# A change to a kernel

A Trainium2 kernel in Tile. Each change is traced through the code before it is run; then its result is given, and at the end why.

## The inputs

From the reference program:

~~~python
kernel_name = 'mk_cond_resid_d2_seqx_r2_c85c95'
~~~

The reference program's inputs, by name, type and shape:

~~~text
x: float32 [8, 512, 512]
cond_1024: float32 [8, 512]
L0_cond_base_layer: float32 [512, 512]
L0_cond_w1: float32 [512, 512]
L0_cond_b1: float32 [512]
L0_cond_w2: float32 [512, 8192]
L0_cond_b2: float32 [8192]
L0_cond_ln_g: float32 [512]
L0_cond_ln_b: float32 [512]
L1_cond_router_W: float32 [1024, 8]
L1_cond_router_bias: float32 [8]
L1_cond_w1: float32 [512, 1024]
L1_cond_w3: float32 [512, 1024]
L1_cond_w2: float32 [1024, 512]
L1_cond_W1e: float32 [8, 512, 512]
L1_cond_W2e: float32 [8, 512, 512]
~~~

## The kernel

This version passes the check below.

~~~python
from contextlib import ExitStack
import concourse.bass as bass
import concourse.tile as tile
from concourse import mybir
from concourse.masks import make_identity
from concourse._compat import with_exitstack
F32 = mybir.dt.float32
F16 = mybir.dt.float16
I32 = mybir.dt.int32
U32 = mybir.dt.uint32
AF = mybir.ActivationFunctionType
ALU = mybir.AluOpType
AX = mybir.AxisListType
P = 128
D = 512
NB = 8
NT = 32
NE = 8
HS = 1024
RANK = 8
NSLOT = 71
NFULL = 64
WHERE = 8
NST = 5
PRE = (0, 5, 3, 4, 1)
POST = (2, 6, 7)
LN_EPS = 1e-5
SX = 16.0
SBASE = 16.0
SXA = 64.0
SH = 64.0
SW = 1024.0
SZ = 4.0
SG = 0.25
PASSES = ((0, 0), (0, 1), (1, 0))
@with_exitstack
def cond_resid_kernel(
    ctx: ExitStack,
    tc: tile.TileContext,
    x: bass.AP,
    cond: bass.AP,
    base_layer: bass.AP,
    c_w1: bass.AP,
    c_b1: bass.AP,
    c_w2: bass.AP,
    c_b2: bass.AP,
    ln_g: bass.AP,
    ln_b: bass.AP,
    router_W: bass.AP,
    router_bias: bass.AP,
    s_w1: bass.AP,
    s_w3: bass.AP,
    s_w2: bass.AP,
    W1e: bass.AP,
    W2e: bass.AP,
    out: bass.AP,
):
    nc = tc.nc
    PSUM = bass.MemoryType.PSUM
    xf = x.flatten_outer_dims()
    cst = ctx.enter_context(tc.tile_pool(name="cst", bufs=1, side="left"))
    big = ctx.enter_context(tc.tile_pool(name="big", bufs=1, side="left"))
    dram = ctx.enter_context(tc.tile_pool(name="dram", bufs=1, space=bass.MemoryType.DRAM))
    ps = ctx.enter_context(tc.tile_pool(name="ps", bufs=1, space=PSUM))
    x2d = dram.tile([NT * P, 2 * D], F16, name="x2d")
    bd = dram.tile([NB * 4 * P, D], F32, name="bd")
    yd = dram.tile([NSLOT * P, D], F32, name="yd")
    def bank(tag, bufs, name, shape=(P, 512), dtype=F32):
        return ps.tile(list(shape), dtype, tag=tag, bufs=bufs, name=name)
    def split(hi, lo, src, scale, lo_engine=None):
        nc.scalar.activation(hi, src, AF.Copy, scale=scale)
        (lo_engine or nc.vector).scalar_tensor_tensor(lo, src, scale, hi, op0=ALU.mult, op1=ALU.subtract)
    identF = cst.tile([P, P], F32, name="identF")
    make_identity(nc, identF)
    bias8 = cst.tile([P, NE], F32, name="bias8")
    s_all = cst.tile([P, NT, NE], F32, name="s_all")
    r16 = cst.tile([P, 4, 16], F16, name="r16")
    tb = cst.tile([P, NB, NE], F32, name="tb")
    sl = cst.tile([P, 2, NT], U32, name="sl")
    gate = cst.tile([P, 2, NT], F32, name="gate")
    ids = cst.tile([P, NSLOT], U32, name="ids")
    eidx = cst.tile([1, NSLOT + 1], I32, name="eidx")
    xt = big.tile([P, NB, 4, 2, 4, P], F16, name="xt")
    ws1 = big.tile([P, 2, 4, HS], F16, name="ws1")
    ws3 = big.tile([P, 2, 4, HS], F16, name="ws3")
    ws2 = big.tile([P, 2, 8, D], F16, name="ws2")
    wk = ctx.enter_context(tc.tile_pool(name="wk", bufs=1, side="left", reuse_waits="tile"))
    w2e = xt.rearrange("p e t h c m -> p e (t h c m)").rearrange("p e (h c o) -> p e h c o", h=2, c=4)
    room = [w[:, h].rearrange("p c n -> p (c n)")[:, k * 2048 : (k + 1) * 2048] for w in (ws1, ws3) for h in range(2) for k in range(2)]
    w2st, w2hl = room[:NST], [v.rearrange("p (h w) -> p h w", h=2) for v in room[NST:]]
    w2st = [v.bitcast(F32) for v in w2st]
    ws2v = ws2.rearrange("p a f o -> p (a f o)")
    xbp = ws2v[:, 0 : NB * 4 * P].rearrange("p (b c m) -> p b c m", b=NB, c=4)
    y0a = ws2v[:, 4096:8192].bitcast(F32).rearrange("p (t o) -> p t o", t=4)
    def transposed(dst, src):
        nc.sync.dma_start_transpose(dst, src)
    def stile(tag, bufs, name, shape=(P, D), dtype=F32):
        return wk.tile(list(shape), dtype, tag=tag, bufs=bufs, name=name)
    def shared_blocks(blocks):
        prev = None
        def second(lo, hi):
            b, f, a, py, _ = prev
            for t in range(lo, hi):
                for i, (ha, hw) in enumerate(PASSES):
                    nc.tensor.matmul(
                        py[t],
                        a[:, ha, t * P : (t + 1) * P],
                        ws2[:, hw, f, :],
                        start=(f == 0 and i == 0),
                        stop=(f == 7 and i == 2),
                    )
        def finished():
            b, f, _, py, finish = prev
            if f == 7:
                for t in range(4):
                    finish(b, t, py[t])
        py = None
        for b, xsrc, finish in blocks:
            for f in range(8):
                pp = []
                for i, w in enumerate((ws1, ws3)):
                    pp.append(bank(("p1", "p3")[i], 1, f"pp{b}_{f}_{i}"))
                    n = 0
                    for c in range(4):
                        for hw, hx in PASSES:
                            nc.tensor.matmul(
                                pp[i],
                                w[:, hw, c, f * P : (f + 1) * P],
                                xsrc[:, :, hx, c, :],
                                start=(n == 0),
                                stop=(n == 11),
                            )
                            n += 1
                    yield b, f, i
                s = stile("s", 2, f"s{b}_{f}")
                nc.scalar.activation(s, pp[0], AF.Silu, scale=1.0 / SW)
                mark["dve"] = nc.vector.tensor_tensor(s, pp[1], s, op=ALU.mult)
                a = stile("aT", 2, f"a{b}_{f}", (P, 2, D), F16)
                split(a[:, 0, :], a[:, 1, :], s, SG / SW)
                if prev is not None:
                    second(0, 2)
                    yield b, f, 2
                    second(2, 4)
                    finished()
                    yield b, f, 3
                if f == 0:
                    py = [bank("py", 4, f"py{b}_{t}") for t in range(4)]
                prev = (b, f, a, py, finish)
        yield None
        second(0, 4)
        finished()
    mark = {}
    KS = 1.0 / (SG * SW * 3.0)
    spot = cst.tile([P, 1], F32, name="spot")
    def warm_table(func):
        nc.scalar.activation(spot, identF[:, 0:1], func)
    rest = {}
    def preload(b, t):
        if t < 4 and b != PRE[-1]:
            rest[b, t] = wtile("xg", 3, f"rest{b}_{t}", (P, 2 * D), F16)
            r0 = b * 512 + t * P
            nc.sync.dma_start(rest[b, t], x2d[r0 : r0 + P, :])
    def finish_pre(b, t, py):
        r0 = b * 512 + t * P
        acc = stile("fx", 3, f"facc{b}_{t}")
        if b == PRE[-1]:
            if t % 2:
                nc.scalar.activation(acc, py, AF.Copy, scale=KS)
            else:
                nc.vector.tensor_scalar_mul(acc, py, KS)
        else:
            xh = rest.pop((b, t))
            nc.vector.scalar_tensor_tensor(acc, py, KS, xh[:, 0:D], op0=ALU.mult, op1=ALU.add)
            nc.vector.tensor_tensor(acc, acc, xh[:, D : 2 * D], op=ALU.add)
            preload(b, t + 2)
        nc.sync.dma_start(bd[r0 : r0 + P, :], acc)
    with ExitStack() as c12:
        p12 = c12.enter_context(tc.tile_pool(name="p12", bufs=1, side="right", reuse_waits="tile"))
        identH = p12.tile([P, P], F16, name="identH")
        nc.vector.tensor_copy(identH, identF)
        y0r = p12.tile([P, 2, 4, D], F32, name="y0r")
        def y0_of(b, t):
            if b == 0:
                return y0a[:, t, :]
            if b < 3:
                return y0r[:, b - 1, t, :]
            return early(b + 3)[:, t, :]
        b1sb = p12.tile([P, 4], F32, name="b1sb")
        rwsb = p12.tile([P, 8, NE], F32, name="rwsb")
        b2sb = p12.tile([P, 2, 4, RANK], F32, name="b2sb")
        bw = p12.tile([P, 2, 4, D], F16, name="bw")
        def early(b):
            v = xt[:, b].rearrange("p t h c m -> p (t h c m)").bitcast(F32)
            return v.rearrange("p (c o) -> p c o", c=4)
        def base_weights(c):
            st = early(5)[:, c, :]
            nc.sync.dma_start(st, base_layer[c * P : (c + 1) * P, :])
            d = st[:, c * P : (c + 1) * P]
            nc.vector.scalar_tensor_tensor(d, identF, 2.0, d, op0=ALU.mult, op1=ALU.add)
            split(bw[:, 0, c, :], bw[:, 1, c, :], st, SBASE)
        def x_load(b, h):
            xs = p12.tile([P, 2, D], F32, tag="stg", bufs=4, name=f"xs{b}_{h}")
            r0 = b * 512 + h * 256
            nc.sync.dma_start(xs, xf[r0 : r0 + 256, :].rearrange("(t p) c -> p t c", p=P))
            return xs
        def x_turn(b, t, xs):
            pt = bank(("tr", "rs")[t % 2], 1, f"xp{b}_{t}", (P, 4, P))
            for c in range(4):
                nc.tensor.transpose(pt[:, c, :], xs[:, c * P : (c + 1) * P], identF)
            split(xt[:, b, t, 0], xt[:, b, t, 1], pt, SX)
        def x_block(b):
            for h in range(2):
                xs = x_load(b, h)
                for i in range(2):
                    x_turn(b, 2 * h + i, xs[:, i, :])
        def base_mm(po, b, t, stop):
            n = 0
            for c in range(4):
                for hx, hb in PASSES:
                    nc.tensor.matmul(
                        po,
                        xt[:, b, t, hx, c, :],
                        bw[:, hb, c, :],
                        start=(n == 0),
                        stop=(stop and n == 11),
                    )
                    n += 1
        def base_block(b):
            for t in range(4):
                po = bank(("p1", "p3")[t % 2], 1, f"pb{b}_{t}")
                base_mm(po, b, t, True)
                nc.scalar.activation(y0_of(b, t), po, AF.Copy, scale=1.0 / (SX * SBASE))
        ones8 = p12.tile([NB, P], F32, name="ones8")
        nc.vector.memset(ones8, 1.0)
        opening = c12.enter_context(ExitStack())
        opening.enter_context(
            tc.manual_schedule(engines={mybir.EngineType.DVE, mybir.EngineType.Activation})
        )
        cond_sb = p12.tile([NB, D], F32, tag="x2", bufs=2, name="cond_sb")
        gb = w2hl[-1][:NB].rearrange("p h w -> p (h w)").bitcast(F32).rearrange("p (a d) -> p a d", a=2)
        warm_table(AF.Sqrt)
        for t in range(4):
            xs = p12.tile([P, D], F32, tag="stg", bufs=4, name=f"xs0_{t}")
            nc.sync.dma_start(xs, xf[t * P : (t + 1) * P, :])
            base_weights(t)
            if t == 0:
                nc.sync.dma_start(cond_sb, cond)
                nc.sync.dma_start(gb[:, 0, :], ln_g[None, :].to_broadcast([NB, D]))
                nc.sync.dma_start(gb[:, 1, :], ln_b[None, :].to_broadcast([NB, D]))
            x_turn(0, t, xs)
            if t == 2:
                cT = p12.tile([P, 2, 4, NB], F32, name="cT")
                pct = bank("py", 4, "pct", (P, 2, 4, NB))
                for i, src in enumerate((ae, cond_sb)):
                    for c in range(4):
                        nc.tensor.transpose(pct[:, i, c, :], src[:, c * P : (c + 1) * P], identF[:NB, :NB])
                nc.vector.tensor_copy(cT, pct)
            if t == 1:
                stats = p12.tile([NB, 6], F32, name="stats")
                nc.vector.bn_stats(stats, cond_sb)
                mv = p12.tile([NB, 2], F32, name="mv")
                nc.vector.bn_aggr(mv, stats)
                ve = p12.tile([NB, 1], F32, name="ve")
                nc.vector.tensor_scalar_add(ve, mv[:, 1:2], LN_EPS)
                rec = p12.tile([NB, 1], F32, name="rec")
                nc.vector.reciprocal(rec, ve)
                rs0 = p12.tile([NB, 1], F32, name="rs0")
                nc.scalar.activation(rs0, rec, AF.Sqrt)
                warm_table(AF.Gelu)
                tn = p12.tile([NB, 1], F32, name="tn")
                nc.vector.tensor_mul(tn, rs0, rs0)
                nc.vector.tensor_mul(tn, tn, ve)
                nc.vector.tensor_scalar(tn, tn, -0.5, 1.5, op0=ALU.mult, op1=ALU.add)
                rs = p12.tile([NB, 1], F32, name="rs")
                nc.vector.tensor_mul(rs, rs0, tn)
                ae = p12.tile([NB, D], F32, tag="x2", bufs=2, name="ae")
                nc.vector.tensor_scalar(ae, cond_sb, mv[:, 0:1], rs, op0=ALU.subtract, op1=ALU.mult)
                nc.vector.tensor_mul(ae, ae, gb[:, 0, :])
                nc.vector.tensor_add(ae, ae, gb[:, 1, :])
        w1st = early(7)
        for h in range(2):
            nc.sync.dma_start(
                w1st[:, 2 * h : 2 * h + 2, :],
                c_w1[h * 256 : (h + 1) * 256, :].rearrange("(c p) j -> p c j", p=P),
            )
        with nc.allow_non_contiguous_dma(reason="small vectors"):
            nc.sync.dma_start(b1sb, c_b1.rearrange("(c p) -> p c", p=P))
        pht = bank("py", 4, "pht", (P, 4, NB))
        for j in range(4):
            for c in range(4):
                nc.tensor.matmul(
                    pht[:, j, :],
                    w1st[:, c, j * P : (j + 1) * P],
                    cT[:, 0, c, :],
                    start=(c == 0),
                    stop=(c == 3),
                )
        hF = p12.tile([P, 4, NB], F32, name="hF")
        opening.close()
        for j in range(4):
            nc.scalar.activation(hF[:, j, :], pht[:, j, :], AF.Gelu, bias=b1sb[:, j : j + 1])
        h16 = p12.tile([P, 4, 16], F16, name="h16")
        split(h16[:, :, 0:8], h16[:, :, 8:16], hF, SH)
        x_block(1)
        with nc.allow_non_contiguous_dma(reason="small vectors"):
            nc.sync.dma_start(rwsb, router_W.rearrange("(c p) e -> p c e", p=P))
            nc.sync.dma_start(b2sb, c_b2.rearrange("(a c p r) -> p a c r", a=2, p=P, r=RANK))
        nc.sync.dma_start(bias8, router_bias[None, :].to_broadcast([P, NE]))
        split(r16[:, :, 0:8], r16[:, :, 8:16], rwsb[:, 0:4, :], SW)
        ptl = bank("py", 4, "ptl", (NB, NE))
        for c in range(4):
            nc.tensor.matmul(
                ptl, cT[:, 1, c, :], rwsb[:, 4 + c, :], start=(c == 0), stop=(c == 3)
            )
        tl = p12.tile([NB, NE], F32, name="tl")
        nc.vector.tensor_copy(tl, ptl)
        tld = p12.tile([NB, NB, NE], F32, name="tld")
        nc.vector.tensor_tensor(
            tld,
            tl[:, None, :].to_broadcast([NB, NB, NE]),
            identF[:NB, :NB, None].to_broadcast([NB, NB, NE]),
            op=ALU.mult,
        )
        ptb = bank("py", 4, "ptb", (P, NB, NE))
        nc.tensor.matmul(ptb, ones8, tld, start=True, stop=True)
        nc.vector.tensor_copy(tb, ptb)
        pxw = [bank("py", 4, f"pxw{a}", (P, 4, RANK, 16)) for a in range(2)]
        xab = [p12.tile([P, 4 * RANK, NB], F32, tag="sz", bufs=6, name=f"xab{a}") for a in range(2)]
        xap = p12.tile([P, NB, 4, 64], F16, name="xap")
        nc.gpsimd.memset(xap.rearrange("p b c m -> p (b c m)").bitcast(F32), 0.0)
        nc.gpsimd.memset(xbp.rearrange("p b c m -> p (b c m)").bitcast(F32), 0.0)
        zero = xbp.rearrange("p b c m -> p (b c m)").bitcast(F32).rearrange("p (n o) -> p n o", o=D)
        for i in range(NFULL, NSLOT, 4):
            n = min(4, NSLOT - i)
            nc.sync.dma_start(
                yd[i * P : (i + n) * P, :].rearrange("(n p) o -> p n o", p=P), zero[:, :n, :]
            )
        xbt = p12.tile([P, NB, D], F16, name="xbt")
        def w2_piece(n):
            a, ch, kc = n // 16, (n // 4) % 4, n % 4
            st, wh = w2st[n % NST], w2hl[n % (8 - NST)]
            c0 = a * 4096 + ch * 1024
            nc.sync.dma_start(st, c_w2[kc * P : (kc + 1) * P, c0 : c0 + 1024])
            split(wh[:, 0, :], wh[:, 1, :], st, SW)
            for r in range(RANK):
                for hw in range(2):
                    nc.tensor.matmul(
                        pxw[a][:, ch, r, :],
                        wh[:, hw, :].rearrange("p (d r) -> p r d", r=RANK)[:, r, :],
                        h16[:, kc, :],
                        start=(ch == 0 and kc == 0 and r == 0 and hw == 0),
                        stop=(ch == 3 and kc == 3 and r == RANK - 1 and hw == 1),
                        skip_group_check=True,
                    )
        def w2_end(a):
            xr = p12.tile([P, 4 * RANK, NB], F32, tag="x2", bufs=2, name=f"xr{a}")
            nc.vector.tensor_reduce(
                xr, pxw[a].rearrange("p c r (h b) -> p (c r) b h", h=2), AX.X, ALU.add
            )
            nc.vector.scalar_tensor_tensor(
                xab[a],
                xr,
                1.0 / (SH * SW),
                b2sb[:, a].rearrange("p c r -> p (c r)")[:, :, None].to_broadcast([P, 4 * RANK, NB]),
                op0=ALU.mult,
                op1=ALU.add,
            )
            v = xab[a].rearrange("p (c r) b -> p b c r", c=4)
            dst = (xap, xbp)[a]
            hi = dst[:, :, :, 0:8]
            nc.scalar.activation(hi, v, AF.Copy, scale=SXA)
            lo = dst[:, :, :, 8:16] if a == 0 else dst[:, :, :, 16:24]
            for c in range(4):
                nc.vector.scalar_tensor_tensor(
                    lo[:, :, c], v[:, :, c], SXA, hi[:, :, c], op0=ALU.mult, op1=ALU.subtract
                )
            if a == 0:
                for g in (16, 32):
                    nc.vector.tensor_copy(dst[:, :, :, g : g + 16], dst[:, :, :, 0:16])
            else:
                for g in (8, 32, 40):
                    nc.vector.tensor_copy(dst[:, :, :, g : g + 8], hi)
                nc.vector.tensor_copy(dst[:, :, :, 24:32], lo)
                nc.vector.tensor_copy(dst[:, :, :, 64:128], dst[:, :, :, 0:64])
                for b in range(NB):
                    pt = bank(("tr", "rs")[b % 2], 1, f"xbtp{b}", (P, 4, P), F16)
                    for c in range(4):
                        nc.tensor.transpose(pt[:, c, :], xbp[:, b, c, :], identH)
                    nc.vector.tensor_copy(xbt[:, b, :], pt.rearrange("p c o -> p (c o)"))
        szs = {}
        def lowrank_z(b, tag="py", bufs=4):
            pz = bank(tag, bufs, f"pz{b}")
            for c in range(4):
                for hx in range(2):
                    nc.tensor.matmul(
                        pz[64 * hx : 64 * hx + 64, :],
                        xap[:, b, c, :],
                        xt[:, b, :, hx, c, :],
                        start=(c == 0),
                        stop=(c == 3),
                    )
            szs[b] = sz = p12.tile([P, 512], F16, tag="sz", bufs=6, name=f"sz{b}")
            k = SZ / (SX * SXA)
            nc.scalar.activation(sz, pz, AF.Copy, scale=k)
            for lo in (32, 96):
                v = slice(lo, lo + 32)
                nc.vector.scalar_tensor_tensor(
                    sz[v, :], pz[v, :], k, sz[v, :], op0=ALU.mult, op1=ALU.subtract
                )
        for b in range(5):
            if b:
                x_block(b + 1)
            for n in range(8 * b - 1 if b else 0, 8 * b + 7):
                if n < 32:
                    w2_piece(n)
                    if n == 15:
                        w2_end(0)
                    if n == 31:
                        w2_end(1)
            base_block(b)
        lowrank_z(0)
        lowrank_z(5)
        def x2_tile(b, t, fused, tag="tr", po=None):
            if po is None:
                po = bank(tag, 1, f"pl{b}_{t}")
                if fused:
                    base_mm(po, b, t, False)
            nc.tensor.matmul(po, szs[b][:, t * P : (t + 1) * P], xbt[:, b, :], start=not fused, stop=True)
            xh = p12.tile([P, 2, D], F16, tag="x2h", bufs=3, name=f"x2h{b}_{t}")
            if fused:
                split(xh[:, 0, :], xh[:, 1, :], po, 1.0 / (SX * SBASE))
            else:
                x2 = p12.tile([P, D], F32, tag="x2", bufs=2, name=f"x2_{b}_{t}")
                nc.vector.scalar_tensor_tensor(
                    x2, po, 1.0 / (SZ * SXA), y0_of(b, t), op0=ALU.mult, op1=ALU.add
                )
                split(xh[:, 0, :], xh[:, 1, :], x2, 1.0)
            r0 = b * 512 + t * P
            xh = xh.rearrange("p h c -> p (h c)")
            transposed(xt[:, b, t].rearrange("p h c m -> p (h c) m"), xh)
            nc.sync.dma_start(x2d[r0 : r0 + P, :], xh)
        def scores(b, t):
            for c in range(4):
                for hx in range(2):
                    nc.tensor.matmul(
                        prt[:, b, t, :],
                        xt[:, b, t, hx, c, :],
                        r16[:, c, :],
                        start=(c == 0 and hx == 0),
                        stop=(c == 3 and hx == 1),
                    )
            if t == 3:
                lg = s_all[:, 4 * b : 4 * b + 4, :]
                nc.vector.tensor_reduce(
                    lg, prt[:, b].rearrange("p t (h e) -> p t e h", h=2), AX.X, ALU.add
                )
                nc.vector.scalar_tensor_tensor(
                    lg,
                    lg,
                    1.0 / SW,
                    tb[:, b : b + 1, :].to_broadcast([P, 4, NE]),
                    op0=ALU.mult,
                    op1=ALU.add,
                )
        def x_late(b, t):
            xs = p12.tile([P, D], F32, tag="stg", bufs=4, name=f"xs{b}_{t}")
            r0 = b * 512 + t * P
            nc.sync.dma_start(xs, xf[r0 : r0 + P, :])
            xh = p12.tile([P, 2, D], F16, tag="x2h", bufs=3, name=f"xh{b}_{t}")
            split(xh[:, 0, :], xh[:, 1, :], xs, SX)
            transposed(
                xt[:, b, t].rearrange("p h c m -> p (h c) m"), xh.rearrange("p h c -> p (h c)")
            )
        def load_shared(n):
            st = p12.tile([P, 1024], F32, tag="stg", bufs=4, name=f"wst{n}")
            if n < 8:
                w, dst, c = (s_w1, ws1, n) if n < 4 else (s_w3, ws3, n - 4)
                nc.sync.dma_start(st, w[c * P : (c + 1) * P, :])
                split(dst[:, 0, c, :], dst[:, 1, c, :], st, SW)
            else:
                f = 2 * (n - 8)
                sv = st.rearrange("p (f o) -> p f o", f=2)
                nc.sync.dma_start(
                    sv, s_w2[f * P : (f + 2) * P, :].rearrange("(f p) o -> p f o", p=P)
                )
                split(ws2[:, 0, f : f + 2, :], ws2[:, 1, f : f + 2, :], sv, SW)
        pls = [bank("py", 4, f"pl5_{t}") for t in range(2)]
        for t in range(2):
            base_mm(pls[t], 5, t, False)
        ctx.enter_context(tc.manual_schedule(engines={mybir.EngineType.PE}))
        for t in range(4):
            x2_tile(0, t, False, ("tr", "rs", "p1", "p3")[t])
        for n in range(12):
            load_shared(n)
        pls += [bank("py", 4, f"pl5_{t}") for t in range(2, 4)]
        for t in range(2, 4):
            base_mm(pls[t], 5, t, False)
        for t in range(4):
            x2_tile(5, t, True, po=pls[t])
        for b, tag in ((3, "tr"), (4, "rs"), (1, "p3"), (2, "tr")):
            lowrank_z(b, tag, 1)
        prt = bank("rs", 1, "prt", (P, NB, 4, 16))
        steps = []
        for b, fused in ((3, False), (4, False), (1, False), (2, False), (6, True), (7, True)):
            if fused:
                steps.append((lowrank_z, b, "tr", 1))
            steps += [(x2_tile, b, t, fused) for t in range(4)]
        late = [(x_late, b, t) for b in (6, 7) for t in range(4)]
        waiting = [(b, t) for b in (0, 5) for t in range(4)]
        fresh = []
        flow = shared_blocks([(b, xt[:, b], finish_pre) for b in PRE])
        for b, f, place in flow:
            if place == 0 and f > 0 or (f, place) == (0, 1) or f == 7:
                for w in waiting:
                    scores(*w)
                waiting, fresh = fresh, []
            if steps:
                step, *args = steps.pop(0)
                step(*args)
                if step is x2_tile:
                    fresh.append(args[:2])
            if len(steps) <= 17 and late:
                step, *args = late.pop(0)
                step(*args)
            if (f, place) == (7, 3):
                break
        for w in waiting + fresh:
            scores(*w)
    p3 = ctx.enter_context(tc.tile_pool(name="p3", bufs=1, side="right", reuse_waits="tile"))
    w1t = p3.tile([P, NE, 2, 4, D], F16, name="w1t")
    w1v = w1t.rearrange("p e h c o -> p e (h c o)")
    def wtile(tag, bufs, name, shape=(P, D), dtype=F32):
        return p3.tile(list(shape), dtype, tag=tag, bufs=bufs, name=name)
    def dispatch():
        spare = w1v[:, 6:8].rearrange("p e n -> p (e n)")
        A, B = (
            spare[:, n : n + 1024].bitcast(F32).rearrange("p (a n) -> p a n", a=2)
            for n in (5120, 6144)
        )
        C = spare[:, 7168:8192].rearrange("p (a n) -> p a n", a=4)
        made = [0]
        def scratch(n, dtype, c=w1v[:, 3]):
            k = n * (1 if dtype == F16 else 2)
            made[0] += k
            v = c[:, made[0] - k : made[0]]
            return v if dtype == F16 else v.bitcast(dtype)
        iotaI, tokI = scratch(P, I32), scratch(NT, I32)
        iotaF, tokF, iotaH = scratch(P, F32), scratch(NT, F32), scratch(P, F16)
        ones, tri = scratch(P, F16), scratch(P, F16)
        idf = scratch(2 * NT, F32).rearrange("p (t k) -> p t k", k=2)
        d8 = scratch(6 * NE, F32).rearrange("p (i e) -> p i e", e=NE)
        n8 = scratch(NE, I32)
        nc.gpsimd.iota(iotaI, pattern=[[1, P]], base=0, channel_multiplier=0)
        nc.gpsimd.iota(tokI, pattern=[[P, NT]], base=-2048, channel_multiplier=1)
        nc.vector.tensor_copy(iotaF, iotaI)
        nc.vector.tensor_copy(iotaH, iotaI)
        nc.vector.tensor_copy(tokF, tokI)
        nc.vector.memset(ones, 1.0)
        nc.gpsimd.affine_select(
            out=tri,
            in_=ones,
            compare_op=ALU.is_gt,
            fill=0.0,
            base=0,
            pattern=[[1, P]],
            channel_multiplier=-1,
        )
        cn, sc = A[:, 0, :], A[:, 1, :]
        slm, tmp = B[:, 0, :], B[:, 1, :]
        nc.scalar.activation(s_all, s_all, AF.Sigmoid)
        sel = A[:, 0, :].rearrange("p (t e) -> p t e", e=NE)
        nc.vector.tensor_tensor(
            sel, s_all, bias8[:, None, :].to_broadcast([P, NT, NE]), op=ALU.add
        )
        mx = A[:, 1, :].rearrange("p (t e) -> p t e", e=NE)
        ix = B[:, 0, :].rearrange("p (t e) -> p t e", e=NE).bitcast(U32)
        for t in range(NT):
            nc.vector.max(mx[:, t, :], sel[:, t, :])
            nc.vector.max_index(ix[:, t, :], mx[:, t, :], sel[:, t, :])
            if t % 8 == 7:
                yield
        nc.vector.tensor_copy(idf, ix[:, :, 0:2])
        te = lambda a: a.rearrange("p (t e) -> p t e", e=NE)
        et = lambda a: a.rearrange("p (e t) -> p e t", t=NT)
        for k in range(2):
            nc.vector.tensor_tensor(
                te(C[:, k, :]),
                iotaF[:, None, 0:NE].to_broadcast([P, NT, NE]),
                idf[:, :, k : k + 1].to_broadcast([P, NT, NE]),
                op=ALU.is_equal,
            )
        nc.vector.tensor_add(C[:, 2, :], C[:, 0, :], C[:, 1, :])
        for _ in range(4):
            yield
        pd = bank("tr", 1, "pd", (P, 2, 256))
        nc.tensor.matmul(pd[:, 0, :], tri, C[:, 2, :], start=True, stop=True)
        nc.tensor.matmul(pd[:, 1, :], ones, C[:, 2, :], start=True, stop=True)
        nc.vector.tensor_copy(et(cn), te(pd[:, 1, :]).rearrange("p t e -> p e t"))
        nc.vector.tensor_tensor_scan(sc, cn, cn, 0.0, op0=ALU.add, op1=ALU.max)
        yield
        send, ne, nt, tinc, adj = (d8[:, i, :] for i in range(5))
        nc.vector.tensor_copy(send, et(sc)[:, :, NT - 1])
        nc.vector.tensor_copy(ne[:, 0:1], send[:, 0:1])
        nc.vector.tensor_tensor(ne[:, 1:], send[:, 1:], send[:, : NE - 1], op=ALU.subtract)
        nc.vector.tensor_scalar_add(n8, ne, 127.0)
        nc.vector.tensor_single_scalar(n8, n8, 7, op=ALU.logical_shift_right)
        nc.vector.tensor_copy(nt, n8)
        nc.vector.tensor_tensor_scan(tinc, nt, nt, 0.0, op0=ALU.add, op1=ALU.max)
        nc.vector.tensor_tensor(adj, tinc, nt, op=ALU.subtract)
        nc.vector.scalar_tensor_tensor(adj, adj, 128.0, ne, op0=ALU.mult, op1=ALU.add)
        nc.vector.tensor_tensor(adj, adj, send, op=ALU.subtract)
        yield
        nc.vector.tensor_tensor(sc, sc, cn, op=ALU.subtract)
        nc.vector.tensor_tensor(
            et(sc), et(sc), adj[:, :, None].to_broadcast([P, NE, NT]), op=ALU.add
        )
        nc.vector.tensor_tensor(
            te(slm), te(pd[:, 0, :]), et(sc).rearrange("p e t -> p t e"), op=ALU.add
        )
        yield
        E = A.rearrange("p a (n k t) -> p (a n) k t", k=2, t=NT)
        slf, sk = E[:, 0], E[:, 1]
        qrf, den = E[:, 2:4], E[:, 4:6].rearrange("p a b t -> p (a b) t")
        qr = E[:, 6:8].bitcast(U32)
        for k in range(2):
            nc.vector.tensor_tensor(tmp, slm, C[:, k, :], op=ALU.mult)
            nc.vector.tensor_reduce(slf[:, k, :], te(tmp), AX.X, ALU.add)
        yield
        nc.vector.tensor_copy(sl, slf)
        nc.vector.tensor_single_scalar(qr[:, 0], sl, 7, op=ALU.logical_shift_right)
        nc.vector.tensor_single_scalar(qr[:, 1], sl, 127, op=ALU.bitwise_and)
        nc.vector.tensor_copy(qrf, qr)
        cmp = (
            B[0:1].rearrange("p a b -> p (a b)").bitcast(F16)[:, : NSLOT * NE]
        ).rearrange("p (j e) -> p j e", e=NE)
        nc.vector.tensor_tensor(
            cmp,
            iotaF[0:1, 0:NSLOT, None].to_broadcast([1, NSLOT, NE]),
            tinc[0:1, None, :].to_broadcast([1, NSLOT, NE]),
            op=ALU.is_ge,
        )
        ef = C[0:1, 3, :].bitcast(F32)[:, :NSLOT]
        nc.vector.tensor_reduce(ef, cmp, AX.X, ALU.add)
        nc.vector.tensor_scalar_min(eidx[:, :NSLOT], ef, float(NE - 1))
        nc.vector.tensor_copy(eidx[:, NSLOT:], tinc[0:1, NE - 1 : NE])
        yield
        rt = w1v[:, 4:6].rearrange("p e (n m) -> p (e n) m", m=P)
        qt = spare[:, : 2 * NT * NSLOT]
        qt = qt.rearrange("p (n j) -> p n j", j=NSLOT)
        H = NT // 4
        for k in range(2):
            for i in range(4):
                n0, ts = k * NT + i * H, slice(i * H, (i + 1) * H)
                nc.vector.tensor_tensor(
                    rt[:, n0 : n0 + H],
                    iotaH[:, None, :].to_broadcast([P, H, P]),
                    qrf[:, 1, k, ts, None].to_broadcast([P, H, P]),
                    op=ALU.is_equal,
                )
                yield
                q = qt[:, n0 : n0 + H]
                nc.vector.tensor_tensor(
                    q,
                    iotaH[:, None, :NSLOT].to_broadcast([P, H, NSLOT]),
                    qrf[:, 0, k, ts, None].to_broadcast([P, H, NSLOT]),
                    op=ALU.is_equal,
                )
                nc.vector.tensor_tensor(
                    q, q, tokF[:, ts, None].to_broadcast([P, H, NSLOT]), op=ALU.mult
                )
                yield
        for k in range(2):
            nc.vector.tensor_tensor(
                tmp, s_all.rearrange("p t e -> p (t e)"), C[:, k, :], op=ALU.mult
            )
            nc.vector.tensor_reduce(sk[:, k, :], te(tmp), AX.X, ALU.add)
        yield
        nc.vector.tensor_add(den[:, 0], sk[:, 0], sk[:, 1])
        nc.vector.tensor_scalar_add(den[:, 1], den[:, 0], 1e-9)
        nc.vector.reciprocal(den[:, 2], den[:, 1])
        nc.vector.tensor_single_scalar(den[:, 1], den[:, 0], 1e-9, op=ALU.is_gt)
        nc.vector.tensor_scalar(den[:, 3], den[:, 1], -0.5, 0.5, op0=ALU.mult, op1=ALU.add)
        nc.vector.tensor_mul(den[:, 2], den[:, 2], den[:, 1])
        for k in range(2):
            nc.vector.tensor_mul(gate[:, k, :], sk[:, k, :], den[:, 2])
            nc.vector.tensor_add(gate[:, k, :], gate[:, k, :], den[:, 3])
        nc.vector.tensor_scalar_mul(gate, gate, 1.0 / 3.0)
        for _ in range(6):
            yield
        pa = bank("tr", 1, "pa", (P, NSLOT))
        for n in range(2 * NT):
            nc.tensor.matmul(pa, rt[:, n], qt[:, n], start=(n == 0), stop=(n == 2 * NT - 1))
        nc.vector.tensor_scalar_add(ids, pa, 2048.0)
    def load_expert(src, dst, e, c):
        st = wtile("hT", 4, f"est{e}_{c}")
        nc.sync.dma_start(st, src[e, c * P : (c + 1) * P, :])
        split(dst[:, e, 0, c, :], dst[:, e, 1, c, :], st, SW)
    xgs, xts = {}, {}
    def gather(xg, j):
        nc.gpsimd.indirect_dma_start(
            out=xg,
            out_offset=None,
            in_=x2d,
            in_offset=bass.IndirectOffsetOnAxis(ap=ids[:, j : j + 1], axis=0),
        )
    def ex_gather(j):
        xgs[j] = wtile("xg", 3, f"xg{j}", (P, 2 * D), F16)
        gather(xgs[j], j)
    def ex_turn(j, xT):
        xts[j] = xT
        transposed(xT.rearrange("p h c m -> p (h c) m"), xgs.pop(j))
    sort = dispatch()
    loads = [(W1e, w1t, e, c) for e in range(3) for c in range(4)]
    loads += [(W2e, w2e, e, c) for e in POST for c in range(4)]
    tail = [(W1e, w1t, e, c) for e in range(3, NE) for c in range(4)]
    preload(PRE[0], 0)
    preload(PRE[0], 1)
    for at in flow:
        if at is None:
            break
        b, f, place = at
        if (b, f, place) == (PRE[-1], 7, 2):
            warm_table(AF.Gelu)
        if (b, f, place) == (PRE[-1], 6, 3):
            for j in range(2):
                ex_gather(j)
            ex_turn(0, wtile("hT", 4, "xgt0", (P, 2, 4, P), F16))
        if (f, place) == (7, 0):
            for t in range(2):
                preload(b, t)
        if next(sort, 0) == 0:
            loads += tail
            tail = []
        if f == 1 and place == 0 and b != PRE[0]:
            done = PRE[PRE.index(b) - 1]
            loads += [(W2e, w2e, done, c) for c in range(4)]
        if place in (1, 3) and loads:
            load_expert(*loads.pop(0))
    assert not tail
    loads += [(W2e, w2e, PRE[-1], c) for c in range(4)]
    while loads:
        load_expert(*loads.pop(0))
    def ex_mm(po, lhs, w, ev):
        n = 0
        for c in range(4):
            for hx, hw in PASSES:
                nc.tensor.matmul(
                    po,
                    lhs[:, hx, c, :],
                    w[:, bass.ds(ev, 1), hw, c, :].rearrange("p a o -> p (a o)"),
                    start=(n == 0),
                    stop=(n == 11),
                )
                n += 1
    LAG = 2
    hts, evs = {}, {}
    def ex_up(j, po, xT, g, hh, hT):
        evs[j] = nc.tensor.value_load(eidx[0:1, j : j + 1], min_val=0, max_val=NE - 1)
        ex_mm(po, xT, w1t, evs[j])
        nc.scalar.activation(g, po, AF.Gelu, scale=1.0 / SW)
        split(hh[:, 0, :], hh[:, 1, :], g, 1.0)
        transposed(hT.rearrange("p h c m -> p (h c) m"), hh.rearrange("p h c -> p (h c)"))
    def ex_down(i, po, hT, y):
        ex_mm(po, hT, w2e, evs.pop(i))
        nc.scalar.activation(y, po, AF.Copy, scale=1.0 / SW)
        nc.sync.dma_start(yd[i * P : (i + 1) * P, :], y)
    def ex_first(j):
        ph = bank(("p1", "p3")[j % 2], 1, f"ph{j}")
        g = stile("s", 2, f"g{j}")
        hh = stile("fx", 3, f"hh{j}", (P, 2, D), F16)
        hts[j] = wtile("hT", 4, f"ht{j}", (P, 2, 4, P), F16)
        ex_up(j, ph, xts.pop(j), g, hh, hts[j])
    def ex_second(i):
        po = bank("py", 4, f"pe{i}")
        ex_down(i, po, hts.pop(i), stile("s", 2, f"y{i}"))
    def ex_x(j):
        ex_turn(j, stile("aT", 2, f"xgt{j}", (P, 2, 4, P), F16))
    more = nc.values_load(eidx[0:1, NSLOT : NSLOT + 1], min_val=NFULL, max_val=NSLOT)
    def ex_more():
        xg = wtile("xg", 3, "xgm", (P, 2 * D), F16)
        xT = stile("aT", 2, "xtm", (P, 2, 4, P), F16)
        hT = [wtile("hT", 4, f"htm{i}", (P, 2, 4, P), F16) for i in range(2)]
        g = stile("s", 2, "gm")
        hh = stile("fx", 3, "hhm", (P, 2, D), F16)
        y = stile("fx", 3, "ym")
        ph = [bank(t, 1, f"ph{t}m") for t in ("p1", "p3")]
        po = bank("py", 4, "pom")
        def some(lo, hi):
            for j in range(lo, hi + 1):
                if j < hi:
                    gather(xg, j)
                    transposed(xT.rearrange("p h c m -> p (h c) m"), xg)
                    ex_up(j, ph[j % 2], xT, g, hh, hT[j % 2])
                if j > lo:
                    ex_down(j - 1, po, hT[(j - 1) % 2], y)
        with tc.If(more > NFULL):
            some(NFULL, NFULL + 2)
            with tc.If(more > NFULL + 2):
                some(NFULL + 2, NSLOT)
    with tc.manual_schedule(engines={mybir.EngineType.Pool}):
        for j in range(NFULL + LAG):
            if j == WHERE:
                ex_more()
            if j + 2 < NFULL:
                ex_gather(j + 2)
            if j + 1 < NFULL:
                ex_x(j + 1)
            if j < NFULL:
                ex_first(j)
            if j == 0:
                for _ in flow:
                    pass
            if j == NFULL - 1:
                warm_table(AF.Silu)
            if j >= LAG:
                ex_second(j - LAG)
    np_ = len(POST)
    rows = w1v[:, np_:].rearrange("p e n -> p (e n)").bitcast(F32).rearrange(
        "p (n o) -> p n o", o=D
    )
    nrow = [0]
    def row():
        nrow[0] += 1
        return rows[:, 4 + (nrow[0] - 1) % (4 * (NE - np_) - 4), :]
    def fetch(n):
        ys = []
        if n // 4 in POST:
            acc = rows[:, n % 4, :]
        else:
            acc = row()
            nc.sync.dma_start(acc, bd[n * P : (n + 1) * P, :])
        if n // 4 in POST + PRE[-1:]:
            xh = row().bitcast(F16)
            nc.sync.dma_start(xh, x2d[n * P : (n + 1) * P, :])
            if n // 4 in POST:
                nc.gpsimd.tensor_tensor(acc, xh[:, 0:D], xh[:, D : 2 * D], op=ALU.add)
            else:
                nc.gpsimd.tensor_tensor(acc, acc, xh[:, 0:D], op=ALU.add)
                nc.gpsimd.tensor_tensor(acc, acc, xh[:, D : 2 * D], op=ALU.add)
        for k in range(2):
            y = row()
            nc.gpsimd.indirect_dma_start(
                out=y,
                out_offset=None,
                in_=yd,
                in_offset=bass.IndirectOffsetOnAxis(ap=sl[:, k, n : n + 1], axis=0),
            )
            ys.append(y)
        return n, acc, ys
    def add_experts(n, acc, ys):
        with tc.issue_after(mark["dve"].ins):
            for k in range(2):
                nc.vector.scalar_tensor_tensor(
                    acc, ys[k], gate[:, k, n : n + 1], acc, op0=ALU.mult, op1=ALU.add
                )
    def result(n, acc):
        nc.sync.dma_start(out[n * P : (n + 1) * P, :], acc)
    accs = {}
    def finish_post(b, t, py):
        n = b * 4 + t
        acc = accs.pop(n)
        nc.vector.scalar_tensor_tensor(acc, py, KS, acc, op0=ALU.mult, op1=ALU.add)
        result(n, acc)
    for i, b in enumerate(POST):
        for t in range(4):
            r0 = b * 512 + t * P
            transposed(
                w1v[:, i, t * 1024 : (t + 1) * 1024].rearrange("p (i m) -> p i m", m=P),
                x2d[r0 : r0 + P, :],
            )
    pre = [4 * b + t for b in PRE for t in range(4)]
    queue = pre[:6] + [4 * POST[0] + t for t in range(4)] + pre[6:14]
    queue += [4 * POST[1] + t for t in range(4)] + pre[14:]
    queue += [4 * POST[2] + t for t in range(4)]
    turned = [w1v[:, i].rearrange("p (t h c m) -> p t h c m", t=4, h=2, c=4) for i in range(3)]
    fetched = []
    places = 0
    for at in shared_blocks([(b, turned[i], finish_post) for i, b in enumerate(POST)]):
        if at is None:
            continue
        places += 1
        if places % 2 == 0 and queue and (len(queue) > 4 or places > 68):
            fetched.append(fetch(queue.pop(0)))
        if places % 2 == 1 and (len(fetched) > 3 or fetched and not queue):
            n, acc, ys = fetched.pop(0)
            add_experts(n, acc, ys)
            if n // 4 in POST:
                accs[n] = acc
            else:
                result(n, acc)
    assert not queue and not fetched
_INS = [
    "x",
    "cond_1024",
    "L0_cond_base_layer",
    "L0_cond_w1",
    "L0_cond_b1",
    "L0_cond_w2",
    "L0_cond_b2",
    "L0_cond_ln_g",
    "L0_cond_ln_b",
    "L1_cond_router_W",
    "L1_cond_router_bias",
    "L1_cond_w1",
    "L1_cond_w3",
    "L1_cond_w2",
    "L1_cond_W1e",
    "L1_cond_W2e",
]
_OUTS = [((NT * P, D), "float32")]
def kernel(**inputs):
    import numpy as _np
    import concourse.bacc as _bacc
    import concourse.tile as _tile
    from concourse import mybir as _mybir
    from concourse.bass_utils import run_bass_kernel_spmd as _run
    nc = _bacc.Bacc("TRN2", target_bir_lowering=False, num_devices=1)
    arrays, args = {}, []
    for name in _INS:
        a = _np.ascontiguousarray(inputs[name])
        arrays[f"in_{name}_dram"] = a
        args.append(
            nc.dram_tensor(
                f"in_{name}_dram", a.shape, _mybir.dt.from_np(a.dtype), kind="ExternalInput"
            ).ap()
        )
    for i, (shape, dtype) in enumerate(_OUTS):
        dt = _mybir.dt.from_np(_np.dtype(dtype))
        args.append(nc.dram_tensor(f"out_{i}_dram", shape, dt, kind="ExternalOutput").ap())
    with _tile.TileContext(nc) as tc:
        cond_resid_kernel(tc, *args)
    r = _run(nc, [arrays], core_ids=[0])
    return r.results[0]["out_0_dram"].reshape(NB, NT * P // NB, D)
~~~

## The check

Each version is built for the chip and then run in the instruction-level simulator with its race detector on. The run must end, and the outputs must be finite and agree with the reference within bounds. A version can fail by a data race, a semaphore race, a deadlock, NaN or inf, wrong values, a read of memory that it has not written, or a refusal by the build. The simulator fills memory that was never written with NaN and refuses most reads of bytes that still belong to an earlier tile. Tile gives a tile its slot at its first write; tiles of one tag take their slots in the order in which the code first writes them, while other ready work may be reordered; a deadlock over slots is found when the kernel is built.

## Change 1, to the kernel above

~~~diff
--- before.py
+++ after.py
@@ -325,7 +325,7 @@
         nc.tensor.matmul(ptb, ones8, tld, start=True, stop=True)
         nc.vector.tensor_copy(tb, ptb)
         pxw = [bank("py", 4, f"pxw{a}", (P, 4, RANK, 16)) for a in range(2)]
-        xab = [p12.tile([P, 4 * RANK, NB], F32, tag="sz", bufs=6, name=f"xab{a}") for a in range(2)]
+        xab = [p12.tile([P, NB, 4 * RANK], F32, tag="sz", bufs=6, name=f"xab{a}") for a in range(2)]
         xap = p12.tile([P, NB, 4, 64], F16, name="xap")
         nc.gpsimd.memset(xap.rearrange("p b c m -> p (b c m)").bitcast(F32), 0.0)
         nc.gpsimd.memset(xbp.rearrange("p b c m -> p (b c m)").bitcast(F32), 0.0)
@@ -358,35 +358,36 @@
                 xr, pxw[a].rearrange("p c r (h b) -> p (c r) b h", h=2), AX.X, ALU.add
             )
             nc.vector.scalar_tensor_tensor(
-                xab[a],
+                xab[a].rearrange("p b m -> p m b"),
                 xr,
                 1.0 / (SH * SW),
                 b2sb[:, a].rearrange("p c r -> p (c r)")[:, :, None].to_broadcast([P, 4 * RANK, NB]),
                 op0=ALU.mult,
                 op1=ALU.add,
             )
-            v = xab[a].rearrange("p (c r) b -> p b c r", c=4)
-            dst = (xap, xbp)[a]
-            hi = dst[:, :, :, 0:8]
-            nc.scalar.activation(hi, v, AF.Copy, scale=SXA)
-            lo = dst[:, :, :, 8:16] if a == 0 else dst[:, :, :, 16:24]
+        def parts(a, dst, bs, lo):
+            v = xab[a][:, bs].rearrange("p b (c r) -> p (b c) r", c=4)
+            d = dst[:, bs].rearrange("p b c m -> p (b c) m")
+            nc.scalar.activation(d[:, :, 0:8], v, AF.Copy, scale=SXA)
+            nc.vector.scalar_tensor_tensor(
+                d[:, :, lo : lo + 8], v, SXA, d[:, :, 0:8], op0=ALU.mult, op1=ALU.subtract
+            )
+            return d
+        def xa_parts():
+            d = parts(0, xap, slice(0, NB), 8)
+            for g in (16, 32):
+                nc.vector.tensor_copy(d[:, :, g : g + 16], d[:, :, 0:16])
+        def xb_parts(bs):
+            d = parts(1, xbp, bs, 16)
+            nc.vector.tensor_copy(d[:, :, 8:16], d[:, :, 0:8])
+            nc.vector.tensor_copy(d[:, :, 24:32], d[:, :, 16:24])
+            nc.vector.tensor_copy(d[:, :, 32:48], d[:, :, 0:16])
+            nc.vector.tensor_copy(d[:, :, 64:112], d[:, :, 0:48])
+        def xb_turn(b, tag):
+            pt = bank(tag, 1, f"xbtp{b}", (P, 4, P), F16)
             for c in range(4):
-                nc.vector.scalar_tensor_tensor(
-                    lo[:, :, c], v[:, :, c], SXA, hi[:, :, c], op0=ALU.mult, op1=ALU.subtract
-                )
-            if a == 0:
-                for g in (16, 32):
-                    nc.vector.tensor_copy(dst[:, :, :, g : g + 16], dst[:, :, :, 0:16])
-            else:
-                for g in (8, 32, 40):
-                    nc.vector.tensor_copy(dst[:, :, :, g : g + 8], hi)
-                nc.vector.tensor_copy(dst[:, :, :, 24:32], lo)
-                nc.vector.tensor_copy(dst[:, :, :, 64:128], dst[:, :, :, 0:64])
-                for b in range(NB):
-                    pt = bank(("tr", "rs")[b % 2], 1, f"xbtp{b}", (P, 4, P), F16)
-                    for c in range(4):
-                        nc.tensor.transpose(pt[:, c, :], xbp[:, b, c, :], identH)
-                    nc.vector.tensor_copy(xbt[:, b, :], pt.rearrange("p c o -> p (c o)"))
+                nc.tensor.transpose(pt[:, c, :], xbp[:, b, c, :], identH)
+            nc.vector.tensor_copy(xbt[:, b, :], pt.rearrange("p c o -> p (c o)"))
         szs = {}
         def lowrank_z(b, tag="py", bufs=4):
             pz = bank(tag, bufs, f"pz{b}")
@@ -415,8 +416,7 @@
                     w2_piece(n)
                     if n == 15:
                         w2_end(0)
-                    if n == 31:
-                        w2_end(1)
+                        xa_parts()
             base_block(b)
         lowrank_z(0)
         lowrank_z(5)
@@ -484,27 +484,47 @@
                     sv, s_w2[f * P : (f + 2) * P, :].rearrange("(f p) o -> p f o", p=P)
                 )
                 split(ws2[:, 0, f : f + 2, :], ws2[:, 1, f : f + 2, :], sv, SW)
-        pls = [bank("py", 4, f"pl5_{t}") for t in range(2)]
-        for t in range(2):
+        def base5(t):
+            pls.append(bank("py", 4, f"pl5_{t}"))
             base_mm(pls[t], 5, t, False)
+        pls = []
         ctx.enter_context(tc.manual_schedule(engines={mybir.EngineType.PE}))
-        for t in range(4):
-            x2_tile(0, t, False, ("tr", "rs", "p1", "p3")[t])
-        for n in range(12):
-            load_shared(n)
-        pls += [bank("py", 4, f"pl5_{t}") for t in range(2, 4)]
-        for t in range(2, 4):
-            base_mm(pls[t], 5, t, False)
-        for t in range(4):
-            x2_tile(5, t, True, po=pls[t])
-        for b, tag in ((3, "tr"), (4, "rs"), (1, "p3"), (2, "tr")):
-            lowrank_z(b, tag, 1)
+        with tc.manual_schedule(
+            engines={mybir.EngineType.DVE, mybir.EngineType.Activation}
+        ):
+            w2_end(1)
+            xb_parts(slice(0, 1))
+            load_shared(0)
+            base5(0)
+            xb_turn(0, "tr")
+            xb_parts(slice(1, NB))
+            for t in range(4):
+                x2_tile(0, t, False, ("tr", "rs", "p1", "p3")[t])
+            base5(1)
+            load_shared(1)
+            load_shared(2)
+            load_shared(3)
+            for i, b in enumerate((5, 3, 4, 1, 2, 6, 7)):
+                xb_turn(b, ("tr", "rs")[i % 2])
+            base5(2)
+            load_shared(4)
+            load_shared(5)
+            base5(3)
+            load_shared(6)
+            load_shared(7)
+            load_shared(8)
+            for t in range(4):
+                x2_tile(5, t, True, po=pls[t])
+            for b, tag in ((3, "tr"), (4, "rs")):
+                lowrank_z(b, tag, 1)
         prt = bank("rs", 1, "prt", (P, NB, 4, 16))
         steps = []
         for b, fused in ((3, False), (4, False), (1, False), (2, False), (6, True), (7, True)):
-            if fused:
+            if b not in (3, 4):
                 steps.append((lowrank_z, b, "tr", 1))
             steps += [(x2_tile, b, t, fused) for t in range(4)]
+        for n in range(9, 12):
+            steps.insert(2 * (n - 9), (load_shared, n))
         late = [(x_late, b, t) for b in (6, 7) for t in range(4)]
         waiting = [(b, t) for b in (0, 5) for t in range(4)]
         fresh = []
~~~

### Trace

1. The diff, hunk by hunk.
 - `xab[a]` becomes `[P, NB, 32]` F32, tag "sz", 6 bufs.
 - `w2_end` writes `xab` through a permuted view. Its tail becomes `parts`, `xa_parts`, `xb_parts` and `xb_turn`, which touch `xap`, `xbp`, `xbt` and banks "tr"/"rs".
 - `w2_end(1)` leaves the `n == 31` place. `xa_parts()` follows `w2_end(0)`.
 - `pls`, `load_shared`, `xb_turn` and `x2_tile` for blocks 0 and 5 are reordered under a DVE/Activation manual schedule. `lowrank_z` for 1 and 2 and `load_shared` 9 to 11 move into `steps`.

2. Layout of `xab`. The write goes through `"p b m -> p m b"`, shape [P, 32, 8], matching `xr` [P, 32, 8] and the broadcast bias. The read `"p b (c r) -> p (b c) r"` has b stride 32 and c stride 8; 32 = 4*8, so (b c) merges into one step of 8. For `xbp`, b stride 512 = 4*128, and for `xap`, 256 = 4*64. All operands are in SBUF with three dims, on VectorE and ScalarE. Legal, and bytes per partition stay 1024.

3. Are the columns of `xbp` still the same? Old: hi at 0, 8, 32, 40; lo at 16, 24; zeros 48:64; then 64:128 repeats 0:64. New: hi at 0, lo at 16, 8:16 = hi, 24:32 = lo, 32:48 = 0:16 = hi hi, and 64:112 = 0:48. Columns 48:64 and 112:128 keep the memset zeros. Identical. In `xap`, hi at 0, lo at 8, with copies at 16 and 32, is also identical.

4. "sz" slots. First writes now run `xab0`, `sz0`, `sz5`, `xab1`, `sz3`, `sz4`: six. `sz1` needs a seventh; `xab0` was last read in `xa_parts`, far earlier. `sz0` is last read by `x2_tile(0,3)` and `sz5` by `x2_tile(5,3)`, both ahead of `sz2` and `sz6` in code. No later tile waits on something issued after it.

5. "py" banks, 4 bufs: `pct`, `pht`, `ptl`, `ptb`, `pxw0`, `pxw1`, `pz0`, `pz5`, `pl5_0` and so on. `pl5_0` takes the bank of `pxw0`, read by `w2_end(0)`. `pl5_1` takes that of `pxw1`, read by `w2_end(1)`, which is now written before `base5(0)`. The `pl5` tiles also follow `pz0` and `pz5`, already evacuated. With PE, DVE and Activation in code order, each release precedes its need. No cycle.

6. Does `load_shared` overwrite live bytes? `load_shared(0)` fills `ws1[:, :, 0]`, which are `room` views holding w2 staging; all 32 pieces precede it in code. `load_shared(8)` fills `ws2[:, 0, 0:2]`, which is `xbp` blocks 0 and 1, and `ws2[:, 1, 0:2]`, which is `y0a` t = 0. All eight `xb_turn` calls and the four `x2_tile(0, t)` calls come first, so the reads stand earlier and Tile orders them.

7. `load_shared` 9, 10, 11 are inserted at 0, 2, 4, so they are popped 1st, 3rd and 5th. `second` reads `ws2[:, :, f]` first at f = 1 for f = 0, filled by `load_shared(8)`. `load_shared(9)` at the first yield covers f = 2, 3; 10 at yield 3 (f = 1, place 0) covers 4, 5; 11 at yield 5 covers 6, 7. All precede their readers.

8. Bank "rs": `lowrank_z(4)` uses it before `prt`. Afterwards the steps use only "tr", one buffer, each evacuated before the next. The late gate `len(steps) <= 17` opens at pop 14; `x_late(6, *)` runs at pops 14 to 17 and `x_late(7, *)` at 18 to 21. The list gives `lowrank_z(6)` at pop 22, and the `y0` in xt 6 and 7 (blocks 3 and 4) was consumed by pop 11. Sound.

9. Is there room for all the steps? The old list held 6*4 + 2 = 26. The new one holds 24 `x2_tile`, four `lowrank_z` (1, 2, 6, 7) and three `load_shared`: 24 + 4 + 3 = 31. The loop pops one per yield: `step, *args = steps.pop(0)`.

10. Yields up to the break. `PRE[0]` = 0. At f = 0, `prev is None`, so only `yield b, f, i` for i = 0, 1: two. Each f from 1 to 7 gives places 0, 1, 2, 3: 28. Total 30, and `if (f, place) == (7, 3): break` fires on the thirtieth, after its pop. First trip pops `load_shared(9)`; trip 12 pops `lowrank_z(1)`; trip 22 `lowrank_z(6)`; trip 27 `lowrank_z(7)`; trips 28, 29, 30 pop `x2_tile(7, 0)`, `(7, 1)`, `(7, 2)`. Entry 31, `x2_tile(7, 3, True)`, remains.

11. Does any later line drain `steps`? After the break comes only `for w in waiting + fresh: scores(*w)`. `fresh` gains an entry only on a pop, so (7, 3) is never there. The later loop over `flow` pops `loads` and never `steps`; no assert checks it.

12. Consequences. In `scores`, the write `lg = s_all[:, 4 * b : 4 * b + 4, :]` stands under `if t == 3`. For b = 7 it never runs, so `s_all[:, 28:32, :]` has no writer before `dispatch`. `s_all` is a "cst" tile with nothing else writing those bytes before `dispatch`. `dispatch` then issues `nc.scalar.activation(s_all, s_all, AF.Sigmoid)` over all 32 columns and reads them. Also rows 3968 to 4095 of `x2d` are never written, yet block 7 is in `POST`, and `transposed(..., x2d[r0 : r0 + P, :])` and `fetch` read them.

13. Weighing. Layout, slot and bank suspicions close. The leftover step is fixed by counts at build time and holds on every schedule. The first effect should be the Sigmoid's read of 128 × 4 × 8 never-written scores, NaN-filled memory; NaN further on would be its consequence. The forecast is a read of memory never written, with NaN as the nearest alternative label.

Verdict before the run: it reads memory that it has not written, or goes out of bounds (chance of passing: 3 in 100).

### Result

The version read memory that it had not written, or went out of bounds.

~~~text
RuntimeError: Attempt to read data for sbuf tensor s_all_75 (id: 8) accessed memory that's partially uninitialized
~~~

## Trying a fix

Steps 9 to 12 found it: 31 entries meet 30 pops, so x2_tile(7, 3) and its scores never run. The message's s_all_75, partially uninitialized, fits `s_all[:, 28:32, :]` without its writer. The repair must make the list 30 entries long; load_shared(9) can run beforehand.

~~~diff
--- before.py
+++ after.py
@@ -514,4 +514,5 @@
             load_shared(7)
             load_shared(8)
+            load_shared(9)
             for t in range(4):
                 x2_tile(5, t, True, po=pls[t])
@@ -524,5 +525,5 @@
                 steps.append((lowrank_z, b, "tr", 1))
             steps += [(x2_tile, b, t, fused) for t in range(4)]
-        for n in range(9, 12):
+        for n in range(10, 12):
             steps.insert(2 * (n - 9), (load_shared, n))
         late = [(x_late, b, t) for b in (6, 7) for t in range(4)]
~~~

Thirty entries meet thirty pops, so the last pop is x2_tile(7, 3) and the closing loop scores it. load_shared(9) overwrites xbp blocks 2 and 3 and y0a t = 1, whose readers all stand earlier. x_late starts at pop 13, after blocks 3 and 4 are consumed by pop 10; its eighth call is at pop 20, before lowrank_z(6) at 21. What remains is a second fault hidden behind the Sigmoid. Chance of passing: 91 in 100.

The patched version passed the check.

The run confirms that 30 entries fit 30 pops and the check finds no second fault behind the Sigmoid; the patched version was not run on a chip. The patch cures the fault, giving up only the place of `load_shared(9)` in `steps`, now under the DVE/Activation schedule. "must make the list 30 entries long" is too strict: fewer would fit, and leftovers could be run after the break, their tiles added to `fresh`, before the closing `scores` loop.

## Why change 1 failed

The deciding rule comes from the code: one entry of `steps` is popped per yield and nothing is drained after the break, so an entry beyond the last yield never runs. Before the change the list held 24 + 2 = 26 entries, four fewer than the yields. A chip would be harmed by the code's own account: none of block 7's scores is written to `s_all`, and `x2d` rows 3968 to 4095 are read without being written.

The trace in hindsight. The forecast was right, and steps 9 to 12 decided it. The message confirms the `s_all` read; it does not report the `x2d` gap of step 12, which has the same cause and is gone in the patched version. The message comes from the simulator, so the build went through and found no deadlock over the slots and banks of steps 4, 5 and 8. A run that stops here does not compare the values that rest on steps 2, 3 and 6 to 8 with the reference. The patched version keeps the `xab` layout, the `xb_turn` order and the early loads, and it passed the check.

To carry over. When work is added to a list that a loop drains one entry per yield, count the entries against the yields before the break. Then check whether any later line or assert handles what is left.
